# A change to a kernel

A Trainium2 kernel in raw Bass. Each change is traced through the code before it is run; then its result is given, and at the end why.

## The inputs

From the reference program:

~~~python
kernel_name = 'mk_seq_postln_d2_jaxref_r4_341c7e'
~~~

The reference program's inputs, by name, type and shape:

~~~text
L0_attn_x: float32 [4, 512, 512]
L0_attn_qk_w: float32 [512, 512]
L0_attn_vg_w: float32 [1024, 512]
L0_attn_o_w: float32 [512, 512]
L0_attn_a_w: float32 [16, 512]
L0_attn_b_w: float32 [16, 512]
L0_attn_b_bias: float32 [16]
L0_attn_beta_bias: float32 [16]
L0_attn_A_log: float32 [16]
L0_attn_dt_bias: float32 [16]
L0_attn_q_conv_w: float32 [256, 1, 4]
L0_attn_k_conv_w: float32 [256, 1, 4]
L0_attn_v_conv_w: float32 [512, 1, 4]
L0_ffn_gate_weight: float32 [8, 512]
L0_ffn_gate_up_weights: float32 [8, 704, 512]
L0_ffn_down_weights: float32 [8, 512, 352]
L0_ffn_shared_gate_up: float32 [1408, 512]
L0_ffn_shared_down: float32 [512, 704]
L1_attn_in_proj_w: float32 [2048, 512]
L1_attn_conv_w: float32 [1024, 4]
L1_attn_conv_b: float32 [1024]
L1_attn_x_proj_w: float32 [160, 1024]
L1_attn_dt_proj_w: float32 [1024, 128]
L1_attn_dt_proj_b: float32 [1024]
L1_attn_A_log: float32 [1024, 16]
L1_attn_D: float32 [1024]
L1_attn_out_proj_w: float32 [512, 1024]
L1_ffn_W_up: float32 [2048, 512]
L1_ffn_W_gate: float32 [2048, 512]
L1_ffn_W_down: float32 [512, 2048]
~~~

## The kernel

This version passes the check below. Parts that the changes do not touch are left out, as marked.

~~~python
from contextlib import ExitStack
import numpy as np
import concourse.bass as bass
from concourse import mybir
F32 = mybir.dt.float32
F32R = mybir.dt.float32r
BF16 = mybir.dt.bfloat16
U32 = mybir.dt.uint32
ALU = mybir.AluOpType
ACT = mybir.ActivationFunctionType
AX_X = mybir.AxisListType.X
ds = bass.ds
P = 128
B, T, D = 4, 512, 512
# ... lines 15 to 35 left out
DI, NS, DTR = 1024, 16, 128
NDT = DI // P
# ... lines 38 to 43 left out
class Chain:
    def __init__(self, eng, sem, base=0):
        self.eng, self.sem, self.base, self.n = eng, sem, base, 0
    def link(self, ins):
        self.n += 1
        ins.then_inc(self.sem, 1)
        self.eng.wait_ge(self.sem, self.base + self.n)
def build(nc, a, out):
    ctx = ExitStack()
    with ctx:
# ... lines 54 to 90 left out
        def view(at, size, pat=None, **kw):
            v = ar[:, at:at + size]
            return v.rearrange(pat, **kw) if pat else v
# ... lines 94 to 132 left out
        c0 = [0]
        def const(n):
            c0[0] += n
            return cst[:, c0[0] - n:c0[0]]
        ident = const(P)
# ... lines 138 to 150 left out
        mamd = const(NDT)
        malog = const(NDT * NS).rearrange("p (c n) -> p c n", c=NDT)
# ... lines 153 to 155 left out
        dtb2 = sb("dtb2", [P, NDT])
        negA2 = sb("negA2", [P, NDT * NS])
# ... lines 158 to 161 left out
        psum = ctx.enter_context(nc.psum_tensor("psum", [P, 8, 512], F32))
# ... lines 163 to 169 left out
        t_scr = scratch("t_scr", (P, TL * T))
        names = """consts xload wload conv_mm first_ok conv_ok qs_ok g_mm g_free g_out vt_out ab_mm gt_mm gt_a gt_d
        gt_row sq_ok nrm_mm std_ok rinv_ok bc_mm bc_used ab_used dch ach pch ini kx_ok g1_mm g_ev m_out
        m_in t_out t_in v_in pt_ok kx2_ok qx_ok tx_ok ax_ok kt_mm kdx_ok ks_mm r_ok tr_mm vn_ok st_mm
# ... lines 174 to 180 stand in the diff
        names += [f"o_out{b}" for b in range(B)] + ["ol_in0", "ol_in1"]
        s = {n: sem(n) for n in names}
        base = {}
        def renew(new, old, at):
            s[new], base[new] = s[old], at
        def wait(eng, name, n):
            eng.wait_ge(s[name], base[name] + n)
# ... lines 188 to 238 left out
        xpw = view(8192, NDT * (DTR + 2 * NS), "p (k m) -> p k m", k=NDT)
        dtw = view(9472, DI)
        cw = view(10496, 2048, "p (s w) -> p s w", s=2)
        xdt = view(12544, 512)
        bcs = view(13056, 512)
        xs = view(13568, 8192, "p (s c t) -> p s c t", s=2, c=NDT)
        dt = view(21760, 8192, "p (s c t) -> p s c t", s=2, c=NDT)
# ... lines 246 to 251 stand in the diff
        tgu = [view(at, 4096, "p (c w m) -> p c w m", c=4, w=2) for at in GU_AT]
        tdn = [view(at, 4096, "p (c m) -> p c m", c=8) for at in DN_AT]
        tg = view(8192, 2048, "p (c m) -> p c m", c=4)
        ts = view(10240, 1024, "p (s t) -> p s t", s=2)
        tu = view(11264, 1024, "p (s t) -> p s t", s=2)
        ta = view(12288, 1024, "p (s t) -> p s t", s=2)
        bc_scr = scratch("bc_scr", (B, 2 * NS, T))
        def attn_post_sync(sp):
# ... lines 260 to 262 left out
            for b in range(B):
# ... lines 264 to 266 left out
                if b >= 2:
                    sp.wait_ge(s["y_mm"], b - 1)
# ... lines 269 to 277 left out
        def ln_act(act, q):
            square_act(act, q)
            root_act(act, q)
        def square_act(act, q):
            act.wait_ge(s["ln_c"], q + 1)
            nc.scalar.activation(lnsq, x[:, :, (q % B) * T:(q % B + 1) * T], ACT.Square).then_inc(s["ln_sq"], 1)
        def root_act(act, q):
            act.wait_ge(s["ln_var"], q + 1)
            nc.scalar.activation(lnstd, psum[:, 7], ACT.Sqrt, bias=epsc[:, 1:2]).then_inc(s["ln_std"], 1)
        def ln_dve(dve, q):
            center_dve(dve, q)
            scale_dve(dve, q)
        def center_dve(dve, q):
            v = nc.vector
            xb = x[:, :, (q % B) * T:(q % B + 1) * T]
            dve.wait_ge(s["ln_mean"], q + 1)
            v.tensor_tensor(xb, xb, psum[:, 7].unsqueeze(1).broadcast_to([P, KT, T]), ALU.subtract).then_inc(s["ln_c"], 1)
        def scale_dve(dve, q):
            root_inverse_dve(dve, q)
            apply_scale_dve(dve, q)
# ... lines 298 to 336 left out
        def moe_sync(sp):
            def shared(n):
# ... lines 339 to 341 left out
                elif n >= back:
                    sp.wait_ge(s["f_gs"], n - back + 1)
# ... lines 344 to 383 left out
            shared(NA)
            shared(NA + 1)
            store(NBLK - 1)
# ... lines 387 to 395 stand in the diff
        NORM_AT = (3, 4, 6, 7, 8)
        def norm_in(b, c, step):
            if b == 0:
# ... lines 399 to 403 left out
        UN = 4 * NS
        def unit(i):
            return 2 * (i // NS), i % NS
        RING = 6
        bc_in = [(s["bc_in0"], 0), (s["bc_in1"], 0)] + [(s[f"f_gin{u}"], 16 * B * SC // 4) for u in range(4)]
        def wait_bc(eng, k):
# ... lines 410 to 419 stand in the diff
            if kind == "z":
                return (36, 39, 42, 43)[i] if b == B - 1 else 8 + 12 * b + i
            return (37, 38, 40, 41)[i] if b == B - 2 else 16 + 12 * b - 8 * (b == B - 1) + i
        def gu1_part(c):
            return a["gu1"][:, 1024 * c:1024 * c + 1024].rearrange("p (w m) -> p w m", w=2)
        def scan_sync(sp):
# ... lines 426 to 433 left out
            def store_bc(b):
                sp.wait_ge(s["xd_ok"], 2 * b + (2 if b else 1))
                sp.dma_start(bc_scr[b], bcs[0:2 * NS]).then_inc(s["bc_out"], 16)
                sp.wait_ge(s["bc_out"], 16 * (b + 1))
            def fill_bc(k):
                if k >= RING:
                    wait_product(sp, k - RING)
                rows = bc_scr[k // UN].rearrange("(w n) t -> n w t", w=2)[unit(k % UN)[1]]
# ... lines 442 to 447 left out
            for b in range(B):
                for i in range(UN):
                    it = i // 4 if i % 4 == 0 else UN
# ... lines 451 to 454 left out
                    if b == B - 1:
                        if it in (3, 9, 13, 14):
                            load("z", b, (3, 9, 13, 14).index(it))
                        if it in (4, 7, 10, 11):
                            load("out", b - 1, (4, 7, 10, 11).index(it))
                        if it in (6, 7, 8, 9):
                            c = it - 6
                            if c == 0:
                                sp.wait_ge(s["z_ok"], NDT * b)
                            sp.dma_start(tgu[0][:, c], gu1_part(c)).then_inc(s["tg_in0"], 16)
                    elif b and it in (7, 8, 9, 11):
                        load("out", b - 1, (7, 8, 9, 11).index(it))
# ... lines 467 to 470 left out
                    if it == 15 and b == B - 1:
                        sp.wait_ge(s["y_mm"], 2 * B + b)
# ... lines 473 to 496 left out
        def moe_pool(pool):
# ... lines 498 to 514 left out
            def add_rows(b):
                for t in range(4):
                    i = 4 * b + t
                    wait(pool, "cm_a", 2 * i + 2)
                    nc.gpsimd.tensor_tensor(ytk[:, t], ytk[:, t], G[b][:, t, 1], ALU.add).then_inc(s["cm_ok"], 1)
# ... lines 520 to 528 left out
        def scan_pool(pool):
            def times_b(b, i):
                k, (j, n) = UN * b + i, unit(i)
                if i % 32 == 0:
                    pool.wait_ge(s["du_ok"], 2 * b + i // 32 + 1)
                wait_bc(pool, k)
                pool.wait_ge(s["red_mm"], k + 1)
                nc.gpsimd.tensor_tensor(dB[:, k % 4], du[:, j:j + 2],
                                        BC[:, k % RING, 0].unsqueeze(1).broadcast_to([P, 2, T]),
                                        ALU.mult).then_inc(s["db_ok"], 1)
            def times_c(k):
                pool.wait_ge(s["sc"], 4 + 2 * k + 2)
# ... lines 541 to 553 stand in the diff
                for u in range(2):
                    n = 2 * h + u
                    pool.wait_ge(s["t_s"], n + 2)
                    pool.wait_ge(s["t_up"], n + 2)
                    pool.wait_ge(s["tl_ok"], n + 1)
                    nc.gpsimd.tensor_tensor(ta[:, u], ts[:, u], tu[:, u], ALU.mult).then_inc(s["t_act"], 1)
        def route_exp(act, b):
            act.wait_ge(s["rt_d"], b + 1)
            nc.scalar.activation(r_e, r_e, ACT.Exp).then_inc(s["rt_a"], 1)
        def moe_act(act):
            cp = nc.scalar.copy
            def silu(n):
                act.wait_ge(s["f_g"], n + 1)
                if n >= 2:
                    act.wait_ge(s["f_act"], n - 1)
                nc.scalar.activation(hs[pair(n)], psum[:, 4], ACT.Silu).then_inc(s["f_s"], 1)
            def round_h(n):
# ... lines 571 to 573 left out
                cp(hah[pair(n)], ha[pair(n)]).then_inc(s["f_hh"], 1)
# ... lines 575 to 583 left out
            def hi(k, j):
# ... lines 585 to 591 left out
                p, c0, c1 = piece[j]
                cp(whi[u][0:p, c0:c1], wraw[u][0:p, c0:c1]).then_inc(s["wh_ok"], 1)
# ... lines 594 to 614 left out
            def scale_rows(i):
# ... lines 616 to 619 left out
                for w, o in ((0, ytk[:, t]), (1, G[b][:, t, 1])):
                    nc.scalar.activation(o, G[b][:, t, w], ACT.Identity, scale=wtop[:, w, i:i + 1]).then_inc(s["cm_a"], 1)
# ... lines 622 to 636 left out
            for h in range(NH):
                nx = h // 2 + 1
# ... lines 639 to 641 left out
                if nx < NBLK:
                    hi(nx, 2 * (h % 2))
# ... lines 644 to 647 left out
                if nx < NBLK:
                    hi(nx, 2 * (h % 2) + 1)
# ... lines 650 to 653 left out
            for n in range(NA, NS2):
                silu(n)
                round_h(n)
                b, part = norm_of(n)
                if part == 0:
                    square_act(act, B + b)
                if part == 1:
                    root_act(act, B + b)
# ... lines 662 to 665 left out
        def scan_act(act):
            act.sem_inc(s["dt_ok"], 2)
            ch = Chain(act, s["ach2"])
            ch.link(nc.scalar.activation(negA2[:], malog.rearrange("p c n -> p (c n)"), ACT.Exp))
            ch.link(nc.scalar.mul(negA2[:], negA2[:], -1.0))
            ch.link(nc.scalar.mul(dtb2[:], mamc[:, :, 5], 2.0))
            def first_tap(b, c):
                act.wait_ge(s["c_mm"], NDT * b + c + 1)
                if b and c < 2:
                    act.wait_ge(s["sp_f"], 2 * b)
                if c >= 2:
                    act.wait_ge(s["c_sil"], NDT * b + c - 1)
                nc.scalar.activation(cacc[:, c % 2], psum[:, 4 + c % 2], ACT.Identity, scale=mamc[:, c, 3:4],
                                     bias=mamc[:, c, 4:5]).then_inc(s["c_first"], 1)
            def silu(b, c):
                act.wait_ge(s["c_ok"], 2 + NDT * b + c + 1)
                if b >= 2:
                    act.wait_ge(s["z_ok"], NDT * (b - 2) + c + 1)
                nc.scalar.activation(xs[:, b % 2, c], cacc[:, c % 2], ACT.Silu).then_inc(s["c_sil"], 1)
            def bc_out(b):
                act.wait_ge(s["xp_mm"], 2 * b + (2 if b else 1))
                if b:
                    act.wait_ge(s["bc_out"], 16 * b)
                nc.scalar.copy(bcs[0:2 * NS], psum[0:2 * NS, 5]).then_inc(s["xd_ok"], 1)
# ... lines 690 to 722 stand in the diff
                act.wait_ge(s["red_mm"], 4 + UN * b + NS * (pair + 1))
                for i in range(2):
                    nc.scalar.copy(dt[:, b % 2, 2 * pair + i], psum[:, i]).then_inc(s["ys_ok"], 1)
            for c in range(NDT + 1):
                if c < NDT:
                    first_tap(0, c)
                if c:
                    silu(0, c - 1)
                if c == 3:
                    square_act(act, 2 * B - 1)
                if c == 6:
# ... lines 734 to 788 stand in the diff
                act.dma_start(to[part].rearrange("p c m -> p (c m)" if t == "dn" else "p c w m -> p (c w m)"),
                              a[name][:, 4096 * part:4096 * part + 4096]).then_inc(s[f"{done}{part}"], 16)
        def weight_sums_act(act):
# ... lines 792 to 801 left out
            for j in range(12):
                act.wait_ge(s[f"ab_in{j % 3}"], 16 * (j // 3 + 1))
                nc.scalar.activation(absw[j % 3], absw[j % 3], ACT.Abs, accum_out=tsc[:, j:j + 1]).then_inc(s["ab_ok"], 1)
# ... lines 805 to 807 left out
        def ternary_act(act):
            act.sem_inc(s["t_s"], 1)
            act.sem_inc(s["t_up"], 1)
            def silu(n):
                act.wait_ge(s["t_act"], n + 1)
                act.wait_ge(s["t_g"], n + 1)
                nc.scalar.activation(ts[:, n % 2], psum[:, GT_BANK[n % 2]], ACT.Silu, scale=tsc[:, 15:16]).then_inc(s["t_s"], 1)
            def up(n):
                act.wait_ge(s["t_u"], n + 1)
                nc.scalar.activation(tu[:, n % 2], psum[:, 5], ACT.Identity, scale=tsc[:, 16:17]).then_inc(s["t_up"], 1)
# ... lines 818 to 824 left out
            act.wait_ge(s["z_ok"], NDT * B)
# ... lines 826 to 828 left out
            for b in range(B):
                for c in range(NC1):
                    n = NC1 * b + c
                    silu(n)
# ... lines 833 to 835 left out
                    if q is not None:
                        square_act(act, q)
                    up(n)
                    q = norm_in(b, c, 3)
                    if q is not None:
                        root_act(act, q)
# ... lines 842 to 852 left out
            for i in range(2):
                half = slice(256 * i, 256 * i + 256)
                act.wait_ge(s["ln_var"], q + 1 + i)
                nc.scalar.activation(lnstd[:, half], psum[:, 7 - i, 0:256], ACT.Sqrt, bias=epsc[:, 1:2]).then_inc(s["ln_std"], 1)
        def route_dve(dve, b, ch):
# ... lines 858 to 869 left out
            v.tensor_tensor(both[:, tb], hot[:, 0, tb], hot[:, 1, tb], ALU.add).then_inc(s["mk_ok"], 1)
# ... lines 871 to 907 left out
        def residual_only(dve, q):
            xb = x[:, :, (q % B) * T:(q % B + 1) * T]
            dve.wait_ge(s["y_mm"], q + 1)
            nc.vector.tensor_tensor(xb, xb, psum[:, 0:4], ALU.add).then_inc(s["x_ok"], 1)
        def moe_dve(dve, ch):
            v = nc.vector
            def split_gu(n):
# ... lines 915 to 918 left out
                v.tensor_copy(guh[pair(n)], gu[slot(n)]).then_inc(s["f_gh"], 1)
                dve.wait_ge(s["f_gh"], n + 1)
                v.tensor_tensor(gul[pair(n)], gu[slot(n)], guh[pair(n)].bitcast(F32), ALU.subtract).then_inc(s["f_gs"], 1)
            def split_dn(n):
# ... lines 923 to 926 left out
                v.tensor_copy(dnh[pair(n)], dn[slot(n)]).then_inc(s["f_dh"], 1)
                dve.wait_ge(s["f_dh"], n + 1)
                v.tensor_tensor(dnl[pair(n)], dn[slot(n)], dnh[pair(n)].bitcast(F32), ALU.subtract).then_inc(s["f_ds"], 1)
            def gate_times_up(n):
# ... lines 931 to 934 left out
                v.tensor_tensor(ha[pair(n)], hs[pair(n)], psum[:, 5], ALU.mult).then_inc(s["f_act"], 1)
            def rest(n):
# ... lines 937 to 939 left out
                v.tensor_tensor(hal[pair(n)], ha[pair(n)], hah[pair(n)].bitcast(F32), ALU.subtract).then_inc(s["f_hl"], 1)
# ... lines 941 to 943 left out
            def add_shared(b):
# ... lines 945 to 948 left out
                v.tensor_tensor(xb, xb, psum[:, 0:4], ALU.add).then_inc(s["sx_ok" if b < B - 1 else "x_ok"], 1)
            def lo(k, j):
                u = k % 2
                wait(dve, "wh_ok", 4 * k + j + 1)
                p, c0, c1 = piece[j]
# ... lines 954 to 972 left out
            def add_routed(i):
# ... lines 974 to 979 left out
                v.tensor_tensor(xt, xt, psum[:, 6].rearrange("p (k m) -> p k m", k=KT), ALU.add).then_inc(s["x_ok"] if last else s["cx_ok"], 1)
# ... lines 981 to 1000 left out
            for h in range(NH):
                nx = h // 2 + 1
# ... lines 1003 to 1007 left out
                if nx < NBLK:
                    lo(nx, 2 * (h % 2))
                    lo(nx, 2 * (h % 2) + 1)
# ... lines 1011 to 1014 left out
            for n in range(NA, NS2):
# ... lines 1016 to 1028 left out
                if part == 0:
                    center_dve(dve, B + b)
                if part == 1:
                    scale_dve(dve, B + b)
# ... lines 1033 to 1035 left out
        def residual_dve(dve, q):
            xb = x[:, :, (q % B) * T:(q % B + 1) * T]
            dve.wait_ge(s["y_mm"], q + 1)
            nc.vector.tensor_tensor(xb, xb, psum[:, 0:4], ALU.add).then_inc(s["x_ok"], 1)
            dve.wait_ge(s["x_ok"], q + 1)
            ln_dve(dve, q)
        def residual_tile(dve, b, m):
            xb = x[:, m, b * T:(b + 1) * T]
            if m < 3:
                dve.wait_ge(s["out_mm"], 3 * b + m + 1)
            else:
                dve.wait_ge(s["y_mm"], 2 * B + b + 1)
            bank = OUT_BANK if b < B - 1 else LAST_BANK[m]
            nc.vector.tensor_tensor(xb, xb, psum[:, bank], ALU.add).then_inc(s["res_ok" if m < 3 else "x_ok"], 1)
        def scan_dve(dve):
# ... lines 1051 to 1053 left out
            dve.sem_inc(s["sc"], 4)
            def conv(b, c):
                dve.wait_ge(s["c_first"], NDT * b + c + 1)
                o, ps = cacc[:, c % 2], psum[:, 4 + c % 2]
                for j in (1, 2, 3):
                    ins = v.scalar_tensor_tensor(out=o[:, j:], in0=ps[:, 0:T - j], scalar=mamc[:, c, 3 - j:4 - j],
                                                 in1=o[:, j:], op0=ALU.mult, op1=ALU.add)
# ... lines 1061 to 1076 stand in the diff
                v.tensor_tensor(du[:, 4 * h:4 * h + 4], dt[:, b % 2, 4 * h:4 * h + 4], xs[:, b % 2, 4 * h:4 * h + 4],
                                ALU.mult).then_inc(s["du_ok"], 1)
            def scan(k, t):
# ... lines 1080 to 1087 stand in the diff
                dve.wait_ge(s["sc"], 4 + 2 * k + 2)
# ... lines 1089 to 1099 stand in the diff
                conv(0, c)
                if c == 2:
                    center_dve(dve, 2 * B - 1)
# ... lines 1103 to 1149 stand in the diff
            v = nc.vector
            dve.wait_ge(s["sum_mm"], 1)
            mean = tsc[:, 12:15]
            ch.link(v.tensor_reduce(mean, psum[:, 7, 0:12].rearrange("p (w h) -> p w h", h=4), AX_X, ALU.add))
            ch.link(v.tensor_scalar(mean, mean, D / (F1 * D), EPS_T, ALU.mult, ALU.add))
# ... lines 1155 to 1157 left out
        def ternary_dve(dve):
# ... lines 1159 to 1181 left out
            def residual(b):
                q = 3 * B + b
                xb = x[:, :, b * T:(b + 1) * T]
                dve.wait_ge(s["y_mm"], q + 1)
                v.scalar_tensor_tensor(out=xb, in0=psum[:, 0:4], scalar=tsc[:, 17:18], in1=xb, op0=ALU.mult,
                                       op1=ALU.add).then_inc(s["x_ok"], 1)
# ... lines 1188 to 1191 left out
            residual_tile(dve, B - 1, 0)
            quantise(0, 1)
            residual_tile(dve, B - 1, 1)
            quantise(1, 1)
            residual_tile(dve, B - 1, 2)
            quantise(2, 0)
            residual_tile(dve, B - 1, 3)
# ... lines 1199 to 1223 left out
            for m in range(KT):
                xb = x[:, m, q % B * T:q % B * T + T]
                dve.wait_ge(s["y_mm"], 4 * B + m)
                v.scalar_tensor_tensor(out=xb, in0=psum[:, m], scalar=tsc[:, 17:18], in1=xb, op0=ALU.mult,
                                       op1=ALU.add).then_inc(s["x_ok"], 1)
# ... lines 1229 to 1247 left out
        G_BANK, U_BANK = (4, 0), (5, 1)
        NA = 2 * SC
        NS2 = B * SC
        def pair(n):
# ... lines 1252 to 1262 left out
        def moe_pe(pe):
            mm, tr = nc.tensor.matmul, nc.tensor.transpose
            def gate_or_up(n, w):
                b, done = n // SC, ("f_g", "f_u")[w]
                if w == 0:
                    pe.wait_ge(s["xl_ok"], b + 1)
                    pe.wait_ge(s["f_gh"], n + 1)
                    pe.wait_ge(s["f_gs"], n + 1)
# ... lines 1271 to 1329 left out
            def gate_or_up_b(h, w):
                u = h // 2 % 2
                bank, free, done = ((G_BANK, "bs_ok", "bg_mm"), (U_BANK, "ba_ok", "bu_mm"))[w]
# ... lines 1333 to 1424 left out
            pe.sem_inc(s["y_mm"], B)
        def scan_pe(pe):
            mm = nc.tensor.matmul
            pe.wait_ge(s["xw_in"], 32)
            def proj(kind, b, c, bank, done):
                n = slot_of(kind, b, c // 2)
                pe.wait_ge(s[f"cw_in{n % 2}"], 16 * (n // 2 + 1))
                for k in range(KT):
                    at = ((c % 2) * KT + k) * P
                    ins = mm(psum[:, bank], cw[:, n % 2, at:at + P], x[:, k, b * T:(b + 1) * T], start=(k == 0), stop=(k == KT - 1))
# ... lines 1435 to 1438 left out
            def x_tile(b, c):
                if b:
                    if c < 2:
                        pe.wait_ge(s["dt_ok"], 2 + NDT * b)
                        if b >= 2:
                            pe.wait_ge(s["z_ok"], NDT * (b - 1))
                else:
                    pe.wait_ge(s["ln_done"], B + 1)
                pe.wait_ge(s["c_ok"], NDT * b + c + 1)
                pe.wait_ge(s["ln_done"], B + b + 1)
                proj("x", b, c, 4 + c % 2, "c_mm")
            def bc_part(b, h):
                if h == 0:
                    pe.wait_ge(s["c_sil"], NDT * (b + 1))
                for k in range(4 * h, 4 * h + 4):
                    ins = mm(psum[0:2 * NS, 5], xpw[:, k, DTR:], xs[:, b % 2, k], start=(k == 0), stop=(k == NDT - 1))
                if h:
                    ins.then_inc(s["xp_mm"], 1)
            def xdt_part(b, h):
                if h == 0:
                    pe.wait_ge(s["c_sil"], NDT * (b + 1))
                for k in range(4 * h, 4 * h + 4):
                    ins = mm(psum[:, 4], xpw[:, k, 0:DTR], xs[:, b % 2, k], start=(k == 0), stop=(k == NDT - 1))
                if h:
                    ins.then_inc(s["xp_mm"], 1)
            def dt_tiles(b, c0):
                pe.wait_ge(s["xd_ok"], 2 * b + 2)
                pe.wait_ge(s["c_ok"], 2 + NDT * (b + 1))
                for c in (c0, c0 + 1):
                    pe.wait_ge(s["dt_ok"], NDT * b + c + 1)
                    mm(psum[:, 4 + c % 2], dtw[:, c * P:(c + 1) * P], xdt, start=True, stop=True).then_inc(s["dt_mm"], 1)
            def sums(b, i):
# ... lines 1471 to 1479 stand in the diff
                    pe.wait_ge(s["dt_ok"], 2 + NDT * min(b + 2, B))
                else:
                    pe.wait_ge(s["z_ok"], NDT * b + c - 1)
                proj("z", b, c, 4 + c % 2, "z_mm")
            def output_last(m):
                b, n = B - 1, slot_of("out", B - 1, m)
                pe.wait_ge(s[f"cw_in{n % 2}"], 16 * (n // 2 + 1))
                if m == 0:
                    pe.wait_ge(s["z_ok"], NDT * b + NDT - 2)
                if m == 2:
                    pe.wait_ge(s["ys_ok"], NDT * B)
                for k in range(NDT):
                    if m == 0 and k == NDT - 2:
                        pe.wait_ge(s["z_ok"], NDT * B)
# ... lines 1494 to 1496 left out
                pe.drain().then_inc(s["out_mm" if m < 3 else "y_mm"], 1)
            def output(b, m, h):
                n = slot_of("out", b, m)
                if h == 0:
                    pe.wait_ge(s["z_ok"], NDT * (b + 1))
# ... lines 1502 to 1504 left out
                    if m:
                        pe.wait_ge(s["res_ok"], 3 * b + m)
# ... lines 1507 to 1509 left out
                if h:
                    ins.then_inc(s["cw_used"], 1)
                    pe.drain().then_inc(s["out_mm" if m < 3 else "y_mm"], 1)
            for c in range(NDT):
                x_tile(0, c)
# ... lines 1515 to 1519 left out
            for part in (bc_part, xdt_part):
                part(0, 0)
                part(0, 1)
            for c in range(0, NDT, 2):
                dt_tiles(0, c)
            for b in range(B):
                nx = b + 1 if b + 1 < B else None
                out_at = OUT_AT if nx else OUT_LAST
                for i in range(UN):
                    sums(b, i)
                    if b:
                        if i % 2 and i < 2 * NDT:
                            z_tile(b - 1, i // 2)
                        if i in out_at:
                            o = out_at.index(i)
                            output(b - 1, o // 2, o % 2)
                    if b == B - 1 and i in Z_LAST:
                        z_tile(b, Z_LAST.index(i))
                    if b >= 2:
                        if i == 15:
                            mean_pe(pe, 2 * B + b - 2)
# ... lines 1541 to 1554 stand in the diff
            mm = nc.tensor.matmul
            for b in range(B):
                def down(c):
                    pe.wait_ge(s["tl_ok"], NC1 * b + c + 3)
# ... lines 1559 to 1567 left out
                def down_last(cs):
                    for c in cs:
                        pe.wait_ge(s["tl_ok"], NC1 * b + c + 3)
                    for m in range(KT):
# ... lines 1572 to 1575 left out
                        pe.drain().then_inc(s["y_mm"], 1)
                for c in range(NC1):
# ... lines 1578 to 1580 left out
                    for w, bank in ((0, GT_BANK[c % 2]), (1, 5)):
# ... lines 1582 to 1585 left out
                        for k in range(KT):
# ... lines 1587 to 1589 left out
                            mm(psum[:, bank], wt, txh[:, k], start=(k == 0), stop=False)
                            ins = mm(psum[:, bank], wt, txl[:, k], start=False, stop=(k == KT - 1))
# ... lines 1592 to 1600 left out
                if b + 1 < B:
                    down(NC1 - 2)
                    down(NC1 - 1)
                    pe.drain().then_inc(s["y_mm"], 1)
# ... lines 1605 to 1708 left out
        def _(act):
# ... lines 1710 to 1718 left out
            for b in range(B):
                for c in range(NQKV + 1):
                    if c < NQKV:
# ... lines 1722 to 1724 left out
                        nc.scalar.activation(acc[:, c % 2], psum[:, 4 + c % 4], ACT.Identity,
                                             scale=convw[:, c, 3:4]).then_inc(s["first_ok"], 1)
# ... lines 1727 to 1732 left out
                    if c == 4:
# ... lines 1734 to 1742 left out
                        nc.scalar.activation(gt[1], gt[1], ACT.Exp, scale=-1.0).then_inc(s["gt_a"], 1)
# ... lines 1744 to 1746 left out
                    if c == 6:
# ... lines 1748 to 1750 left out
                        nc.scalar.activation(tmpA[0:64, 3], psum[0:64, 0], ACT.Sqrt, bias=epsc[0:64, 0:1]).then_inc(s["std_ok"], 1)
                    if c == 7:
                        act.wait_ge(s["gt_d"], 2 * b + 2)
                        nc.scalar.activation(rows[0:H, 0], gt[0], ACT.Exp, scale=negA[:]).then_inc(s["gt_row"], 1)
# ... lines 1755 to 1780 left out
            def o_root(b):
                if b:
                    act.wait_ge(s["on2"], 4 * b)
                for j in range(4):
                    act.wait_ge(s["ms_mm"], 4 * b + j + 1)
                    nc.scalar.activation(ostd[:, j], psum[:, 4 + j % 2], ACT.Sqrt, bias=epsc[:, 2:3]).then_inc(s["ostd_ok"], 1)
# ... lines 1787 to 1801 left out
        def _(dve):
# ... lines 1803 to 1813 left out
            for b in range(B):
                for c in range(NQKV):
# ... lines 1816 to 1824 left out
                    if c == 5:
                        dve.wait_ge(s["gt_a"], 2 * b + 1)
                        v.tensor_scalar(gt[2], gt[1], 1.0, None, ALU.add).then_inc(s["gt_d"], 1)
# ... lines 1828 to 1830 left out
                    if c == 6:
                        dve.wait_ge(s["gt_a"], 2 * b + 2)
                        ch.link(v.tensor_tensor(gt[3], gt[3], gt[1], ALU.subtract))
                        v.scalar_tensor_tensor(out=gt[0], in0=gt[0], scalar=0.0, in1=gt[3], op0=ALU.max,
                                               op1=ALU.add).then_inc(s["gt_d"], 1)
# ... lines 1836 to 1896 left out
            with dve.Fori(0, NCH // 2) as half:
                for u in range(2):
# ... lines 1899 to 1908 left out
                    v.tensor_tensor(R[:, u], R[:, u], V[:, :, ds(i, 1), :].rearrange("p l o v -> p l (o v)"), ALU.add).then_inc(s["r_ok"], 1)
# ... lines 1910 to 1915 left out
                    v.tensor_tensor(S[:, 1 - u], S[:, 1 - u], psum[:, 7, 0:256].rearrange("p (l v) -> p l v", l=TL),
                                    ALU.add).then_inc(s["s_ok"], 1)
# ... lines 1918 to 1941 left out
        def _(pe):
# ... lines 1943 to 1949 left out
            pe.sem_inc(s["red_mm"], 4)
# ... lines 1951 to 2085 left out
            for b in range(B):
# ... lines 2087 to 2095 left out
                ins.then_inc(s["y_mm"], 1)
# ... lines 2097 to 2105 left out
def kernel(**inp):
# ... lines 2107 to 2132 left out
    conv = np.concatenate([g["L0_attn_q_conv_w"], g["L0_attn_k_conv_w"], g["L0_attn_v_conv_w"]])[:, 0]
# ... lines 2134 to 2139 left out
    mamd = g["L1_attn_D"].reshape(NDT, P).T
# ... lines 2141 to 2154 left out
    gate = np.zeros((rows_all, D), f)
# ... lines 2156 to 2193 left out
~~~

## The check

Each version is built for the chip and then run in the instruction-level simulator with its race detector on. The run must end, and the outputs must be finite and agree with the reference within bounds. A version can fail by a data race, a semaphore race, a deadlock, NaN or inf, wrong values, a read of memory that it has not written, or a refusal by the build. The simulator fills memory that was never written with NaN and refuses most reads of bytes that still belong to an earlier tile.

## Change 1, to the kernel above

~~~diff
--- before.py
+++ after.py
@@ -174,7 +174,7 @@
         s_ok o_mm o_ok osq_ok ostd_ok og_ok ms_mm kst_ok kst_mm xl_in on2 orv y_mm x_ok zr_out rl_out mk_ok sc_out gt_in0 gt_in1 ln_mean ln_c
         ln_c2 ln_sq ln_var ln_std ln_done out_done dvx lg_mm rt_d rt_a f_du f_g f_u
         f_s f_act xw_in cw_used c_mm c_first c_ok c_sil xp_mm xd_ok bc_out dt_mm dt_ok
-        sp_a sp_d sp_f du_ok out_mm res_ok da_ok db_ok sc hc_ok hp_ok red_mm ys_ok y_ok z_mm z_ok f_gh f_gs
+        sp_a sp_d sp_f du_ok out_mm res_ok da_ok db_ok sc hc_ok hp_ok red_mm ys_ok dg_ok z_mm z_ok f_gh f_gs
         f_dh f_ds f_hh f_hl xh_ok xl_ok th_ok tl_ok ab_ok sum_mm sc_ok tq_ok t_g t_u t_s
         t_up t_act t_dn ach2 dch2 dch3 ab_in0 ab_in1 ab_in2""".split()
         names += [f"f_gin{i}" for i in range(4)] + [f"f_din{i}" for i in range(4)] + ["cw_in0", "cw_in1"] + [f"bc_in{q}" for q in range(2)]
@@ -246,6 +246,7 @@
         du = view(29952, 4096, "p (c t) -> p c t", c=NDT)
         BC = view(34048, 6144, "p (r w t) -> p r w t", r=6, w=2)
         dB = view(40192, 4096, "p (s j t) -> p s j t", s=4, j=2)
+        dgl = view(46336, 512, "p (s t m) -> p s t m", s=2, t=2)
         cacc = view(44288, 1024, "p (s t) -> p s t", s=2)
         spu = view(44288, 2048)
         spe = tmpA[:].rearrange("p c t -> p (c t)")
@@ -387,9 +388,11 @@
             for n in range(NA + 2, NS2):
                 shared(n)
         OUT_BANK = 7
-        OUT_AT = (31, 33, 36, 38, 42, 44, 47, 49)
+        X_AT = 16
+        OUT_AT = (32, 34, 41, 42, 45, 46, 49, 50)
+        RES_AT = (36, 44, 48, 52)
         OUT_LAST = (31, 33, 36, 38, 43, 45, 48, 50)
-        RES_AT = (35, 40, 46, 52)
+        RES_LAST = (35, 40, 46, 52)
         LAST_BANK = (2, 3, 0, 1)
         Z_LAST = (20, 22, 40, 42, 54, 56, 59, 61)
         Z_GATE = (24, 26, 44, 46, 58, 60)
@@ -410,10 +413,7 @@
             landed, base = bc_in[k % RING]
             eng.wait_ge(landed, base + 16 * (k // RING + 1))
         def wait_product(eng, k):
-            if k % 2:
-                eng.wait_ge(s["hp_ok"], k // 2 + 1)
-            else:
-                eng.wait_ge(s["hc_ok"], k // 2 + 1)
+            eng.wait_ge(s["hc_ok" if k % 2 else "hp_ok"], k // 2 + 1)
         def slot_of(kind, b, i):
             if kind == "x":
                 return (12 * b - 12 if b >= 2 else 4 * b) + i
@@ -541,13 +541,14 @@
                 nc.gpsimd.tensor_tensor(dB[:, k % 4], dB[:, k % 4],
                                         BC[:, k % RING, 1].unsqueeze(1).broadcast_to([P, 2, T]),
                                         ALU.mult).then_inc(s["hp_ok"], 1)
-            for b in range(B):
-                for i in range(UN):
-                    times_b(b, i)
-                    k = UN * b + i
-                    if i % 2 and k >= 3:
-                        times_c(k - 2)
-            times_c(UN * B - 1)
+            times_b(0, 0)
+            times_b(0, 1)
+            for k in range(0, UN * B, 2):
+                if k + 2 < UN * B:
+                    times_b((k + 2) // UN, (k + 2) % UN)
+                times_c(k)
+                if k + 2 < UN * B:
+                    times_b((k + 3) // UN, (k + 3) % UN)
         def ternary_pool(pool):
             pool.sem_inc(s["t_act"], 2)
             with pool.Fori(0, B * NC1 // 2) as h:
@@ -690,33 +691,54 @@
             def xdt_out(b):
                 act.wait_ge(s["xp_mm"], 2 * b + (1 if b else 2))
                 nc.scalar.copy(xdt, psum[:, 4]).then_inc(s["xd_ok"], 1)
+            def dt_parts(b, c0):
+                if b and c0 == 0:
+                    act.wait_ge(s["db_ok"], UN * (b - 1) + UN // 2)
+                    act.wait_ge(s["sp_f"], 2 * b)
+                for c in (c0, c0 + 1):
+                    act.wait_ge(s["dt_mm"], NDT * b + c + 1)
+                    nc.scalar.activation(spe[:, c * T:(c + 1) * T], psum[:, 4 + c % 2], ACT.Abs, bias=dtb2[:, c:c + 1])
+                    nc.scalar.activation(du[:, c], psum[:, 4 + c % 2], ACT.Relu, bias=dtb2[:, c:c + 1]).then_inc(s["dt_ok"], 1)
             def dt_in(b, c0):
                 for c in (c0, c0 + 1):
                     act.wait_ge(s["dt_mm"], NDT * b + c + 1)
-                    if b >= 2 and c == 0:
+                    if b >= 2 and c0 == 4:
                         act.wait_ge(s["y_mm"], 2 * B + b - 1)
                     nc.scalar.activation(dt[:, b % 2, c], psum[:, 4 + c % 2], ACT.Identity, bias=dtb2[:, c:c + 1]).then_inc(s["dt_ok"], 1)
+            def abs_half(b):
+                z = dt[:, b % 2, 4:8].rearrange("p c t -> p (c t)")
+                act.wait_ge(s["dt_ok"], 2 + NDT * (b + 1))
+                act.wait_ge(s["sp_f"], 2 * b + 1)
+                ch.link(nc.scalar.activation(spe, z, ACT.Abs))
+                ch.link(nc.scalar.activation(z, z, ACT.Relu))
             def exp_half(b, h):
-                act.wait_ge(s["dt_ok"], 2 + NDT * b + 4 * h + 4)
-                if b or h:
-                    act.wait_ge(s["sp_f"], 2 * b + h)
-                ch.link(nc.scalar.activation(spe, dt[:, b % 2, 4 * h:4 * h + 4].rearrange("p c t -> p (c t)"), ACT.Abs))
-                nc.scalar.activation(spe, spe, ACT.Exp, scale=-1.0).then_inc(s["sp_a"], 1)
+                if h == 0:
+                    act.wait_ge(s["dt_ok"], 2 + NDT * b + 4)
+                    act.wait_ge(s["c_sil"], NDT * (b + 1))
+                ch.link(nc.scalar.activation(spe, spe, ACT.Exp, scale=-1.0))
+                nc.scalar.activation(spu, spe, ACT.Identity, bias=1.0).then_inc(s["sp_a"], 1)
             def log_half(b, h):
                 act.wait_ge(s["sp_d"], 2 * b + h + 1)
                 nc.scalar.activation(spu, spu, ACT.Ln).then_inc(s["sp_a"], 1)
+            def skip_diag(b, pair):
+                q = 4 * b + pair
+                if q >= 2:
+                    act.wait_ge(s["red_mm"], 4 + NS * (q - 1))
+                for t in range(2):
+                    c = 2 * pair + t
+                    nc.scalar.activation(dgl[:, q % 2, t], ident, ACT.Identity, scale=mamd[:, c:c + 1]).then_inc(s["dg_ok"], 1)
             def decay(b, i, t):
                 k, (j, n) = UN * b + i, unit(i)
                 if i % 32 == 0 and t == 0:
                     act.wait_ge(s["sp_f"], 2 * b + i // 32 + 1)
                 if k % 2 == 0:
+                    bank = 6
+                    if k or t:
+                        act.wait_ge(s["sc"], 4 + (2 * k + 1 if t else 2 * (k - 2) + 2))
+                else:
                     bank = 2 + t
-                    if k and t == 0:
+                    if k > 1 and t == 0:
                         act.wait_ge(s["hc_ok"], k // 2)
-                else:
-                    bank = 6
-                    if k >= 2 or t:
-                        act.wait_ge(s["sc"], 4 + (2 * k + 1 if t else 2 * (k - 2) + 2))
                 at = (j + t) * NS + n
                 nc.scalar.activation(psum[:, bank], dt[:, b % 2, j + t], ACT.Exp, scale=negA2[:, at:at + 1]).then_inc(s["da_ok"], 1)
             def sums_out(b, pair):
@@ -734,55 +756,66 @@
                     root_act(act, 2 * B - 1)
             bc_out(0)
             xdt_out(0)
-            for h in range(2):
-                dt_in(0, 4 * h)
-                dt_in(0, 4 * h + 2)
-                exp_half(0, h)
-                log_half(0, h)
+            dt_parts(0, 0)
+            dt_parts(0, 2)
+            exp_half(0, 0)
+            dt_in(0, 4)
+            dt_in(0, 6)
+            skip_diag(0, 0)
+            log_half(0, 0)
+            abs_half(0)
+            exp_half(0, 1)
+            log_half(0, 1)
+            decay(0, 0, 0)
             for b in range(B):
                 nx = b + 1 if b + 1 < B else None
                 for i0 in range(0, UN, 2):
-                    decay(b, i0, 0)
                     decay(b, i0, 1)
                     decay(b, i0 + 1, 0)
-                    for i in (i0, i0 + 1):
-                        if b:
-                            if i == 1:
-                                exp_half(b, 1)
-                            if i == 2:
-                                sums_out(b - 1, 3)
-                            if i == 5:
-                                log_half(b, 1)
-                        if i in (18, 34, 50):
-                            sums_out(b, i // NS - 1)
-                        if b >= 2:
-                            if i == 23:
-                                square_act(act, 2 * B + b - 2)
-                            if i == 28:
-                                root_act(act, 2 * B + b - 2)
-                        if nx:
-                            c = (i - 22) // 2
-                            if i % 2 == 0 and 0 <= c < NDT:
-                                first_tap(nx, c)
-                            c = (i - 25) // 2
-                            if i % 2 and 0 <= c < NDT:
-                                silu(nx, c)
-                            if i == 43:
-                                xdt_out(nx)
-                            if i == 47:
-                                bc_out(nx)
-                            if i == 52:
-                                dt_in(nx, 0)
-                            if i == 54:
-                                dt_in(nx, 2)
-                                exp_half(nx, 0)
-                            if i == 57:
-                                dt_in(nx, 4)
-                            if i == 59:
-                                log_half(nx, 0)
-                            if i == 61:
-                                dt_in(nx, 6)
                     decay(b, i0 + 1, 1)
+                    if i0 + 2 < UN:
+                        decay(b, i0 + 2, 0)
+                    elif nx:
+                        decay(nx, 0, 0)
+                    if i0 % NS == 0 and (b or i0):
+                        sums_out(b if i0 else b - 1, (i0 // NS + 3) % 4)
+                    if i0 % NS == 8 and (nx or i0 < 3 * NS):
+                        skip_diag(b if i0 < 3 * NS else nx, (i0 // NS + 1) % 4)
+                    if b:
+                        if i0 == 2:
+                            abs_half(b)
+                        if i0 == 4:
+                            exp_half(b, 1)
+                        if i0 == 6:
+                            log_half(b, 1)
+                    if b >= 2:
+                        if i0 == 22:
+                            square_act(act, 2 * B + b - 2)
+                        if i0 == 28:
+                            root_act(act, 2 * B + b - 2)
+                    if nx:
+                        c = (i0 - X_AT - 6) // 2
+                        if 0 <= c < NDT:
+                            silu(nx, c)
+                        c = (i0 - X_AT - 2) // 2
+                        if 0 <= c < NDT:
+                            first_tap(nx, c)
+                        if i0 == 40:
+                            xdt_out(nx)
+                        if i0 == 42:
+                            bc_out(nx)
+                        if i0 == 46:
+                            dt_parts(nx, 0)
+                        if i0 == 50:
+                            dt_parts(nx, 2)
+                        if i0 == 52:
+                            exp_half(nx, 0)
+                        if i0 == 54:
+                            dt_in(nx, 4)
+                        if i0 == 56:
+                            log_half(nx, 0)
+                        if i0 == 60:
+                            dt_in(nx, 6)
             sums_out(B - 1, 3)
             for t, part in (("dn", 0), ("gu", 2), ("gu", 3), ("dn", 1)):
                 to, name, done = (tdn, "dn1", "td_in") if t == "dn" else (tgu, "gu1", "tg_in")
@@ -1061,16 +1094,18 @@
                     if j < 3:
                         ch.link(ins)
                 ins.then_inc(s["c_ok"], 1)
-            def log1p_parts(b, h):
+            def log1p_rest(b, h):
                 dve.wait_ge(s["sp_a"], 4 * b + 2 * h + 1)
-                ch.link(v.tensor_scalar(spu, spe, 1.0, None, ALU.add))
                 v.scalar_tensor_tensor(out=spe, in0=spu, scalar=-1.0, in1=spe, op0=ALU.add, op1=ALU.subtract).then_inc(s["sp_d"], 1)
             def softplus(b, h):
                 d = dt[:, b % 2, 4 * h:4 * h + 4].rearrange("p c t -> p (c t)")
+                r = d if h else du[:, 0:4].rearrange("p c t -> p (c t)")
                 dve.wait_ge(s["sp_d"], 2 * b + h + 1)
                 dve.wait_ge(s["sp_a"], 4 * b + 2 * h + 2)
                 ch.link(v.tensor_tensor(spu, spu, spe, ALU.subtract))
-                v.scalar_tensor_tensor(out=d, in0=d, scalar=0.0, in1=spu, op0=ALU.max, op1=ALU.add).then_inc(s["sp_f"], 1)
+                if b >= 2 and h == 0:
+                    dve.wait_ge(s["y_mm"], 2 * B + b - 1)
+                v.tensor_tensor(d, r, spu, ALU.add).then_inc(s["sp_f"], 1)
             def times_dt(b, h):
                 dve.wait_ge(s["sp_f"], 2 * b + h + 1)
                 dve.wait_ge(s["c_sil"], NDT * b + 4 * h + 4)
@@ -1080,8 +1115,8 @@
                 if t == 0:
                     dve.wait_ge(s["db_ok"], k + 1)
                 dve.wait_ge(s["da_ok"], 2 * k + t + 1)
-                dA = psum[:, 6 if k % 2 else 2 + t]
-                h = dB[:, k % 4, t] if k % 2 else dA
+                dA = psum[:, 2 + t if k % 2 else 6]
+                h = dA if k % 2 else dB[:, k % 4, t]
                 v.tensor_tensor_scan(h, dA, dB[:, k % 4, t], 0.0, ALU.mult, ALU.add).then_inc(s["sc"], 1)
             def times_c(k):
                 wait_bc(dve, k)
@@ -1089,11 +1124,8 @@
                 v.tensor_tensor(dB[:, k % 4], psum[:, 2:4], BC[:, k % RING, 1].unsqueeze(1).broadcast_to([P, 2, T]),
                                 ALU.mult).then_inc(s["hc_ok"], 1)
             def gate(b, c):
-                xc, yc = xs[:, b % 2, c], dt[:, b % 2, c]
+                yc = dt[:, b % 2, c]
                 dve.wait_ge(s["ys_ok"], NDT * b + c + 1)
-                v.scalar_tensor_tensor(out=yc, in0=xc, scalar=mamd[:, c:c + 1], in1=yc, op0=ALU.mult,
-                                       op1=ALU.add).then_inc(s["y_ok"], 1)
-                dve.wait_ge(s["y_ok"], NDT * b + c + 1)
                 dve.wait_ge(s["z_mm"], NDT * b + c + 1)
                 v.tensor_tensor(yc, yc, psum[:, 4 + c % 2], ALU.mult).then_inc(s["z_ok"], 1)
             for c in range(NDT):
@@ -1103,47 +1135,50 @@
                 if c == 6:
                     scale_dve(dve, 2 * B - 1)
             for h in range(2):
-                log1p_parts(0, h)
+                log1p_rest(0, h)
                 softplus(0, h)
-            times_dt(0, 0)
-            times_dt(0, 1)
+                times_dt(0, h)
             for b in range(B):
                 nx = b + 1 if b + 1 < B else None
+                res_at = RES_AT if nx else RES_LAST
                 for i0 in range(0, UN, 2):
                     k = UN * b + i0
                     scan(k, 0)
+                    if k:
+                        times_c(k - 1)
                     scan(k, 1)
                     scan(k + 1, 0)
-                    times_c(k)
                     scan(k + 1, 1)
-                    for i in (i0, i0 + 1):
-                        if b:
-                            if i == 2:
-                                log1p_parts(b, 1)
-                            if i == 6:
-                                softplus(b, 1)
-                            if i == 8:
-                                times_dt(b, 1)
-                            if i % 2 and 5 <= i < 5 + 2 * NDT:
-                                gate(b - 1, i // 2 - 2)
-                            if i in RES_AT:
-                                residual_tile(dve, b - 1, RES_AT.index(i))
-                        if b == B - 1 and i in Z_GATE:
-                            gate(b, Z_GATE.index(i))
-                        if b >= 2:
-                            if i == 19:
-                                center_dve(dve, 2 * B + b - 2)
-                            if i == 28:
-                                scale_dve(dve, 2 * B + b - 2)
-                        if nx:
-                            if i % 2 and 21 <= i < 21 + 2 * NDT:
-                                conv(nx, (i - 21) // 2)
-                            if i == 56:
-                                log1p_parts(nx, 0)
-                            if i == 60:
-                                softplus(nx, 0)
-                            if i == 61:
-                                times_dt(nx, 0)
+                    if b:
+                        if i0 == 6:
+                            log1p_rest(b, 1)
+                        if i0 == 8:
+                            softplus(b, 1)
+                        if i0 == 10:
+                            times_dt(b, 1)
+                        c = (i0 - 4) // 2
+                        if 0 <= c < NDT:
+                            gate(b - 1, c)
+                        if i0 in res_at:
+                            residual_tile(dve, b - 1, res_at.index(i0))
+                    if b == B - 1 and i0 in Z_GATE:
+                        gate(b, Z_GATE.index(i0))
+                    if b >= 2:
+                        if i0 == 18:
+                            center_dve(dve, 2 * B + b - 2)
+                        if i0 == 28:
+                            scale_dve(dve, 2 * B + b - 2)
+                    if nx:
+                        c = (i0 - X_AT - 4) // 2
+                        if 0 <= c < NDT:
+                            conv(nx, c)
+                        if i0 == 54:
+                            log1p_rest(nx, 0)
+                        if i0 == 58:
+                            softplus(nx, 0)
+                        if i0 == 60:
+                            times_dt(nx, 0)
+            times_c(UN * B - 1)
             for c in range(len(Z_GATE), NDT):
                 gate(B - 1, c)
         def scales_dve(dve, ch):
@@ -1471,9 +1506,14 @@
                 k, (j, n) = UN * b + i, unit(i)
                 if n == 0 and k:
                     pe.wait_ge(s["ys_ok"], NDT * b + j)
+                if n == 0:
+                    q = 4 * b + j // 2
+                    pe.wait_ge(s["dg_ok"], 2 * q + 2)
+                    for t in range(2):
+                        mm(psum[:, t], dgl[:, q % 2, t], xs[:, b % 2, j + t], start=True, stop=False)
                 wait_product(pe, k)
                 for t in range(2):
-                    ins = mm(psum[:, t], ident, dB[:, k % 4, t], start=(n == 0), stop=(n == NS - 1))
+                    ins = mm(psum[:, t], ident, dB[:, k % 4, t], start=False, stop=(n == NS - 1))
                 ins.then_inc(s["red_mm"], 1)
             def z_tile(b, c):
                 if c < 2:
@@ -1541,14 +1581,14 @@
                         if i == 22:
                             var_pe(pe, 2 * B + b - 2)
                     if nx:
-                        if i % 2 == 0 and 16 <= i < 16 + 2 * NDT:
-                            x_tile(nx, i // 2 - 8)
-                        if i in (40, 41):
-                            xdt_part(nx, i - 40)
-                        if i in (43, 45):
-                            bc_part(nx, (i - 43) // 2)
-                        if i in (50, 52, 54, 58):
-                            dt_tiles(nx, 2 * (50, 52, 54, 58).index(i))
+                        if i % 2 == 0 and X_AT <= i < X_AT + 2 * NDT:
+                            x_tile(nx, (i - X_AT) // 2)
+                        if i in (37, 38):
+                            xdt_part(nx, i - 37)
+                        if i in (39, 40):
+                            bc_part(nx, i - 39)
+                        if i in (43, 47, 51, 57):
+                            dt_tiles(nx, 2 * (43, 47, 51, 57).index(i))
             for m in range(KT):
                 output_last(m)
         def ternary_pe(pe):
~~~

### Trace

1. Hunks in order.
 - Names: `y_ok` becomes `dg_ok`.
 - `dgl` is a new view at 46336, size 512, directly after `spu` (44288 to 46336).
 - Tables: `X_AT = 16`, new `OUT_AT`, `RES_AT` (36, 44, 48, 52). `OUT_LAST` keeps its values, and `RES_LAST` holds the old (35, 40, 46, 52).
 - `wait_product`: odd k now waits `hc_ok`, even k waits `hp_ok`.
 - Pool loop: `times_c` on even k, with a new order of `times_b`.
 - ACT functions: `dt_parts`, `abs_half`, `exp_half` (now writes `spu`), `skip_diag`. In `decay`, even k uses bank 6 and odd k uses banks 2 and 3.
 - ACT loop: extras once per pair, keyed by `i0`.
 - DVE: `log1p_rest`, `softplus` reading `du`, `scan`, `gate` without the D term, and a loop keyed by `i0`.
 - PE: a diagonal matmul opens each group in banks 0 and 1, and tile positions move.

2. Products and parity. Pool `times_c(k)` runs for k = 0, 2, ..., 254, so `hp_ok` reaches k//2+1 for even k. DVE runs `times_c(k - 1)` for 1, 3, ..., 253 and finally `times_c(UN * B - 1)`, so `hc_ok` for odd k is k//2+1. Both match `wait_product`. Slot reuse: `times_b` waits `red_mm` at k+1. With 4 preset, that means sums(k-4) is done, so slot k%4 is free.

3. Decay banks.
 - Even k, t=0 waits `sc` at 4+2(k-2)+2, so scan(k-2,1) has read bank 6. With t=1 it waits 4+2k+1, which is scan(k,0).
 - Odd k=3 waits `hc_ok` 1, which is `times_c(1)`, the last reader of banks 2 and 3.
 - DVE issues `times_c(1)` after scan(2,0), which needs no decay later than decay(2,0). ACT issues that before decay(3,0), so there is no cycle.

4. Does Pool stall? It runs times_b(k+2), times_c(k), times_b(k+3). For k=4: times_b(6) needs sums(2), times_c(4) needs scan(4,1), and times_b(7) needs sums(3), whose product comes from DVE at i0=4 after scan(4,0). This moves forward.

5. Are the softplus buffers safe?
 - `dt_parts` writes `du[:, 0:4]` after `db_ok` reaches UN*(b-1)+32, the last Pool read of those columns.
 - `spe` is free of the previous block's softplus by `sp_f` 2b.
 - `exp_half` writes `spu`, which overlaps `cacc`; for h=0 it first waits `c_sil` at NDT*(b+1), and for h=1 `abs_half` waits `sp_f` 2b+1.
 - DVE writes dt columns 0:4 after `y_mm` 2B+b-1 for b≥2, so output(b-2) has read them.
 - `softplus` adds the Relu part from `du` before `times_dt` overwrites it, with `sp_f` between.

6. Diagonal. `skip_diag` q≥2 waits `red_mm` at 4+NS*(q-1), the end of group q-2, so slot q%2 of `dgl` is free. Calls: (0,0) before the loop, then i0 = 8, 24, 40 for pairs 1, 2, 3, and i0=56 for pair 0 of nx. PE waits `dg_ok` 2q+2. The start=True matmul clears the bits of banks 0 and 1, and the rest add on top. It comes after the `ys_ok` wait, so ACT has emptied the banks. The maths equals the removed D term.

7. `sums_out`: i0=0 gives (0+3)%4 = 3 of b-1, and i0=16 gives pair 0. The wait on `red_mm` 4+UN*b+16 can be met, since sums(15) needs only `times_c(15)`, issued at i0=16 after scan(16,0).

8. PE positions for middle blocks. Output halves of m=0 stand at 32 and 34, its residual at DVE i0=36. m=1 is at 41 and 42 with residual 44, m=2 at 45 and 46 with residual 48, m=3 at 49 and 50 with residual 52. All four residual values are even, so `if i0 in res_at` fires for each. The dt tiles at 43, 47, 51 and 57 wait on ACT work at i0 = 42, 46, 50 and 54, and each of those depends on earlier PE work.

9. Last block, b=3: `nx` is None, so `res_at = RES_AT if nx else RES_LAST` gives (35, 40, 46, 52). Which trips hit it? The DVE loop is `for i0 in range(0, UN, 2)`, giving 34, then 36. The value 35 never occurs. The removed code ran `for i in (i0, i0 + 1)`, where i=35 was reached. So `residual_tile(dve, 2, 0)` is never issued. Does any other line issue it? The later `residual_tile(dve, B - 1, ...)` calls are for block 3 only, so none does.

10. Semaphore values.
 - Blocks b=1 and b=2 issued residuals for 0 and 1, with m<3 incrementing `res_ok` three times each, so `res_ok` is 6.
 - In b=3, PE runs OUT_LAST (31, 33, 36, ...). At i=31 and 33 it performs output(2, 0) and raises `out_mm` to 7.
 - At i=36 index 2 gives m=1, h=0, and `pe.wait_ge(s["res_ok"], 3 * b + m)` asks for 3*2+1 = 7.
 - The only increments come from `residual_tile`. The next DVE one is at i0=40: m=1, waiting `out_mm` 3*2+1+1 = 8.
 - PE raises `out_mm` to 8 only after output(2, 1), which stands behind its wait for `res_ok` 7. DVE waits for PE and PE waits for DVE.

11. Can DVE be relieved otherwise? Nothing printed outside `residual_tile` touches `res_ok`. Lines 1502 to 1504, above the wait, are left out, but the printed `if m:` covers m=1. The cycle holds on any schedule.

12. Other odd constants against even `i0`: `Z_GATE` is (24, 26, 44, 46, 58, 60), all even. `OUT_LAST` and `Z_LAST` are used in the PE loop, which still visits every i. ACT uses only even positions. The fault is confined to 35.

13. Weighing. Operands, banks and buffer reuse in steps 2 to 8 show no race. In the last block the residual of output tile 0 for batch 2 is dropped, and PE at i=36 and DVE at i0=40 then wait on each other for ever. A wrong x would come later and is never reached. The forecast is a hang.

Verdict before the run: it deadlocks (chance of passing: 2 in 100).

### Result

The version deadlocked.

~~~text
DeadlockException: Deadlock detected!
simulate(): machine quiescent with 53 timeline(s) still parked — deadlock:
  core 0 I-10433: parked on SemWait { wait: SyncWait { sync_type: semaphore, id: 202, ant_name: Some("db_ok"), wait_mode: sem_ge_imm, wait_value: Some(234), wait_reg: None }, receive_overhead_ns: 11 }
  core 0 I-1522: parked on SemWait { wait: SyncWait { sync_type: semaphore, id: 185, ant_name: Some("cw_used"), wait_mode: sem_ge_imm, wait_value: Some(41), wait_reg: None }, receive_overhead_ns: 0 }
  core 0 I-16985: parked on SemWait { wait: SyncWait { sync_type: semaphore, id: 200, ant_name: Some("res_ok"), wait_mode: sem_ge_imm, wait_value: Some(7), wait_reg: None }, receive_overhead_ns: 29 }
[cut]
~~~

## Trying a fix

Steps 9 and 10 found it: 35 in `RES_LAST` never equals an even `i0`, so `res_ok` stays at 6 and PE parks on 7. One detail differs: `db_ok` 234 is likely DVE's `scan(233, 0)` at i=41, stuck before the residual at 40.

~~~diff
--- before.py
+++ after.py
@@ -393,5 +393,5 @@
         RES_AT = (36, 44, 48, 52)
         OUT_LAST = (31, 33, 36, 38, 43, 45, 48, 50)
-        RES_LAST = (35, 40, 46, 52)
+        RES_LAST = (34, 40, 46, 52)
         LAST_BANK = (2, 3, 0, 1)
         Z_LAST = (20, 22, 40, 42, 54, 56, 59, 61)
~~~

At the end of `i0` 34 DVE now issues `residual_tile(dve, 2, 0)`, where the old i=35 stood. It needs `out_mm` 7 from PE at i=33, whose product `times_c(33)` DVE issued earlier in that trip. `res_ok` then reaches 7 before PE asks at 36, and the residuals at 40, 46 and 52 follow output halves ending at 38, 45 and 50. The remaining risk is a race or wrong value in the reordered last block, hidden so far by the hang. Chance of passing: 88 in 100.

The patched version passed the check.

The run confirms that an even entry for tile 0 ends the hang, and no second fault showed; the patched version was not run on a chip. The patch cures the fault by issuing the missing residual where the kernel before the change had it, and gives up no part of the change. 36 is another place: DVE's scans of that trip need PE only up to sums(33).

## Why change 1 failed

The deciding rule comes from the code: a wait can pass only if enough increments can come without that wait having passed first, and here one was never issued while the next needed work that stood behind that same wait. Before the change, `for i in (i0, i0 + 1)` visited odd positions too. A chip would hang too, as the Trainium skill's page "Debugging Trainium Hangs" says of unsatisfiable semaphore waits.

The trace in hindsight. The forecast was right. Steps 9 and 10 decided it, the first by walking the even `i0` values, the second by counting `res_ok` against PE's wait.

Step 10 closes the loop too directly: DVE enters the trip i0=40 but does not get as far as the residual of tile 1. The loop runs through Pool, whose `times_b` for k=233 needs `red_mm` 234, while PE, parked after sums for k=228, left it at 233.

The readings of steps 2 to 8 fit the patched version, which keeps that code and passed.

To carry over. When a loop that visited every index is rewritten to step by two, test each entry of every position table it looks up, for the last block too, and count the semaphore that the skipped call would have raised.
